# Rework of the last window of the image loop: order of the final image's gating, tables, scatters and chunk epilogues on all engines

A Trainium2 kernel in raw Bass, reviewed for correctness before it was run.

## The reference

~~~python
import numpy as np
import jax
import jax.numpy as jnp
def _softmax(x, axis=-1):
    return jax.nn.softmax(x, axis=axis)
def _gelu(x):
    return jax.nn.gelu(x, approximate=True)
def _silu(x):
    return jax.nn.silu(x)
def _sigmoid(x):
    return jax.nn.sigmoid(x)
def _layernorm(x, axis=-1, eps=1e-05):
    m = jnp.mean(x, axis=axis, keepdims=True)
    v = jnp.var(x, axis=axis, keepdims=True)
    return (x - m) / jnp.sqrt(v + eps)
def _scatter_add(tgt, idx, src, axis=0):
    return tgt.at[idx].add(src)
def _segment_sum(src, seg, n):
    return jax.ops.segment_sum(src, seg, n)
kernel_name = 'mk_vit_tower_postln_d1_tok_img256_r4_6442ec'
def setup_inputs(seed: int=0):
    np.random.seed(seed)
    _w = jnp.asarray
    def _rec_inputs():
        import jax
        import jax.numpy as jnp
        _rk = jax.random.key(seed)
        x = -0.000395706 + 0.999959 * jax.random.normal(jax.random.fold_in(_rk, 1), (32, 1, 224, 224), jnp.float32)
        return x
    x = _rec_inputs()
    def _L0_tok_setup():
        import jax, jax.numpy as jnp
        import numpy as np
        IMAGE_SIZE = 224
        PATCH_SIZE = 7
        EMBED_DIM = 64
        NUM_PATCHES = (IMAGE_SIZE // PATCH_SIZE) ** 2
        PATCH_DIM = PATCH_SIZE ** 2
        key = jax.random.key(seed)
        kx, kw, kb, kp = jax.random.split(key, 4)
        x = jax.random.normal(kx, (64, 1, IMAGE_SIZE, IMAGE_SIZE), dtype=jnp.float32)
        bound = 1.0 / np.sqrt(PATCH_DIM)
        W = jax.random.uniform(kw, (EMBED_DIM, PATCH_DIM), minval=-bound, maxval=bound, dtype=jnp.float32)
        b = jax.random.uniform(kb, (EMBED_DIM,), minval=-bound, maxval=bound, dtype=jnp.float32)
        pos = jax.random.uniform(kp, (1, NUM_PATCHES, EMBED_DIM), dtype=jnp.float32)
        return {'x': x, 'W': W, 'b': b, 'pos': pos}
    _L0_tok_all = _L0_tok_setup()
    _L0_tok_in = {k: v for k, v in _L0_tok_all.items() if k in ('W', 'b', 'pos')}
    del _L0_tok_all
    def _L0_attn_setup():
        import jax, jax.numpy as jnp
        import numpy as np
        import math
        B, S, D = (4, 1024, 64)
        key = jax.random.key(seed)
        ks = jax.random.split(key, 9)
        s = 1.0 / math.sqrt(D)
        return {'src': jax.random.normal(ks[0], (B, S, D), dtype=jnp.float32), 'Wq': jax.random.normal(ks[1], (D, D), dtype=jnp.float32) * s, 'bq': jax.random.normal(ks[2], (D,), dtype=jnp.float32) * s, 'Wk': jax.random.normal(ks[3], (D, D), dtype=jnp.float32) * s, 'bk': jax.random.normal(ks[4], (D,), dtype=jnp.float32) * s, 'Wv': jax.random.normal(ks[5], (D, D), dtype=jnp.float32) * s, 'bv': jax.random.normal(ks[6], (D,), dtype=jnp.float32) * s, 'Wo': jax.random.normal(ks[7], (D, D), dtype=jnp.float32) * s, 'bo': jax.random.normal(ks[8], (D,), dtype=jnp.float32) * s}
    _L0_attn_all = _L0_attn_setup()
    _L0_attn_in = {k: v for k, v in _L0_attn_all.items() if k in ('Wq', 'bq', 'Wk', 'bk', 'Wv', 'bv', 'Wo', 'bo')}
    del _L0_attn_all
    def _L0_ffn_setup():
        import math
        import jax, jax.numpy as jnp
        import numpy as np
        CAPACITY_FACTOR = 1.25
        key = jax.random.key(seed)
        ks = jax.random.split(key, 5)
        B, L, D, F, E = (8, 2048, 64, 256, 8)
        h = jax.random.normal(ks[0], (B, L, D), dtype=jnp.float32)
        gate_w = jax.random.normal(ks[1], (D, E), dtype=jnp.float32) * 0.02
        gate_b = jnp.zeros((E,), dtype=jnp.float32)
        w1 = jax.random.normal(ks[2], (E, D, F), dtype=jnp.float32) * (1.0 / math.sqrt(D))
        b1 = jnp.zeros((E, F), dtype=jnp.float32)
        w2 = jax.random.normal(ks[3], (E, F, D), dtype=jnp.float32) * (1.0 / math.sqrt(F))
        b2 = jnp.zeros((E, D), dtype=jnp.float32)
        return {'h': h, 'gate_w': gate_w, 'gate_b': gate_b, 'w1': w1, 'b1': b1, 'w2': w2, 'b2': b2}
    _L0_ffn_all = _L0_ffn_setup()
    _L0_ffn_in = {k: v for k, v in _L0_ffn_all.items() if k in ('gate_w', 'gate_b', 'w1', 'b1', 'w2', 'b2')}
    del _L0_ffn_all
    return {'x': x, 'L0_tok_W': _L0_tok_in['W'], 'L0_tok_b': _L0_tok_in['b'], 'L0_tok_pos': _L0_tok_in['pos'], 'L0_attn_Wq': _L0_attn_in['Wq'], 'L0_attn_bq': _L0_attn_in['bq'], 'L0_attn_Wk': _L0_attn_in['Wk'], 'L0_attn_bk': _L0_attn_in['bk'], 'L0_attn_Wv': _L0_attn_in['Wv'], 'L0_attn_bv': _L0_attn_in['bv'], 'L0_attn_Wo': _L0_attn_in['Wo'], 'L0_attn_bo': _L0_attn_in['bo'], 'L0_ffn_gate_w': _L0_ffn_in['gate_w'], 'L0_ffn_gate_b': _L0_ffn_in['gate_b'], 'L0_ffn_w1': _L0_ffn_in['w1'], 'L0_ffn_b1': _L0_ffn_in['b1'], 'L0_ffn_w2': _L0_ffn_in['w2'], 'L0_ffn_b2': _L0_ffn_in['b2']}
def reference(x, L0_tok_W, L0_tok_b, L0_tok_pos, L0_attn_Wq, L0_attn_bq, L0_attn_Wk, L0_attn_bk, L0_attn_Wv, L0_attn_bv, L0_attn_Wo, L0_attn_bo, L0_ffn_gate_w, L0_ffn_gate_b, L0_ffn_w1, L0_ffn_b1, L0_ffn_w2, L0_ffn_b2):
    import jax
    import jax.numpy as jnp
    def _L0_tok_ref(x, W, b, pos):
        import jax, jax.numpy as jnp
        import numpy as np
        IMAGE_SIZE = 224
        PATCH_SIZE = 7
        EMBED_DIM = 64
        NUM_PATCHES = (IMAGE_SIZE // PATCH_SIZE) ** 2
        PATCH_DIM = PATCH_SIZE ** 2
        B = x.shape[0]
        p = PATCH_SIZE
        n = IMAGE_SIZE // p
        patches = x.reshape(B, n, p, n, p).transpose(0, 1, 3, 2, 4).reshape(B, n * n, p * p)
        out = jnp.einsum('bnd,ed->bne', patches, W) + b + pos
        return out
    def _L0_attn_ref(src, Wq, bq, Wk, bk, Wv, bv, Wo, bo):
        import jax, jax.numpy as jnp
        import numpy as np
        import math
        B, S, D = (4, 1024, 64)
        q = src @ Wq.T + bq
        k = src @ Wk.T + bk
        v = src @ Wv.T + bv
        row_mask = (q[:, :, 0] != 0) & (k[:, :, 0] != 0)
        mask = row_mask[:, :, None]
        scale = 1.0 / math.sqrt(D)
        scores = jnp.einsum('bid,bjd->bij', q, k) * scale
        scores = jnp.where(mask, scores, jnp.float32(-1000000000.0))
        prob = jax.nn.softmax(scores, axis=-1)
        prob = jnp.where(mask, prob, 0.0)
        out = jnp.einsum('bij,bjd->bid', prob, v)
        return out @ Wo.T + bo
    def _L0_ffn_ref(h, gate_w, gate_b, w1, b1, w2, b2):
        import math
        import jax, jax.numpy as jnp
        import numpy as np
        CAPACITY_FACTOR = 1.25
        B, L, D = h.shape
        E = gate_w.shape[1]
        T = B * L
        C = max(1, math.ceil(CAPACITY_FACTOR * T / E))
        x = h.reshape(T, D)
        logits = x @ gate_w + gate_b
        probs = jax.nn.softmax(logits, axis=-1)
        idx = jnp.argmax(probs, axis=-1)
        prb = jnp.take_along_axis(probs, idx[:, None], axis=1)[:, 0]
        one_hot = jax.nn.one_hot(idx, E, dtype=jnp.float32)
        pos = (jnp.cumsum(one_hot, axis=0) * one_hot).sum(-1).astype(jnp.int32) - 1
        kept = pos < C
        pos_safe = jnp.where(kept, pos, C)
        buf = jnp.zeros((E, C, D), dtype=h.dtype).at[idx, pos_safe].set(x, mode='drop')
        hmid = jax.nn.relu(jnp.einsum('ecd,edf->ecf', buf, w1) + b1[:, None, :])
        ybuf = jnp.einsum('ecf,efd->ecd', hmid, w2) + b2[:, None, :]
        pos_g = jnp.minimum(pos, C - 1)
        y_tok = ybuf[idx, pos_g] * (prb * kept)[:, None]
        y = y_tok.reshape(B, L, D)
        y = jnp.nan_to_num(y, nan=0.0, posinf=10000.0, neginf=-10000.0)
        return y
    h = _L0_tok_ref(x, L0_tok_W, L0_tok_b, L0_tok_pos)
    h = _layernorm(h + _L0_attn_ref(h, L0_attn_Wq, L0_attn_bq, L0_attn_Wk, L0_attn_bk, L0_attn_Wv, L0_attn_bv, L0_attn_Wo, L0_attn_bo), axis=-1)
    h = _layernorm(h + _L0_ffn_ref(h, L0_ffn_gate_w, L0_ffn_gate_b, L0_ffn_w1, L0_ffn_b1, L0_ffn_w2, L0_ffn_b2), axis=-1)
    return h
_drawn_inputs = setup_inputs
def setup_inputs(seed=0):
    import zlib
    import numpy as np
    out = dict(_drawn_inputs(seed))
    spreads = {'L0_ffn_gate_b': (0.0, 0.1), 'L0_ffn_b1': (0.0, 0.8), 'L0_ffn_b2': (0.0, 0.8)}
    factors = {'L0_attn_bq': 4.446, 'L0_attn_bk': 8.0}
    for name, (base, spread) in spreads.items():
        noise = np.random.default_rng([zlib.crc32(name.encode()), seed]).standard_normal(out[name].shape)
        drawn = base * np.exp(spread * noise) if base else spread * noise
        out[name] = jnp.asarray(drawn.astype(out[name].dtype))
    for name, factor in factors.items():
        out[name] = (out[name] * factor).astype(out[name].dtype)
    return out
~~~

## The kernel before

This version passed the check below.

Parts that the change does not touch are left out, as marked.

~~~python
from contextlib import ExitStack
import numpy as np
import concourse.bass as bass
from concourse import mybir
F32 = mybir.dt.float32
F32R = mybir.dt.float32r
BF16 = mybir.dt.bfloat16
U32 = mybir.dt.uint32
ALU = mybir.AluOpType
ACT = mybir.ActivationFunctionType
AX = mybir.AxisListType
NB = 32
S = 1024
D = 64
PATCH = 49
P = 128
NT = S // P
T = NB * S
E = 8
FF = 256
CAP = -(-5 * T // (4 * E))
EPS = 1e-5
FAR = float(1 << 20)
FMAX = 3.4028235e38
ROW = D + 2
KTOK = D + 1 + PATCH
KA = D + 1
CG = D + E
GH = CG + 2
GP = D - 1 + GH
GT = CG + 1
HALF = 512
HB = FF // P
W1C = FF + 1
W2C = HB * D + HB
UNIT = 256
UT = UNIT // P
PAIRS = 2
CT = PAIRS * UT
REGION = T + UNIT
DUMMY = E * REGION
SLOTS = DUMMY + UNIT
BIG = float(1 << 19)
PACK = 1 << 19
NC = (NB * S // UNIT + E) // 4
HOST = [*range(6, NB + 1)]
INSIDE = len(HOST)
# ... lines 48 to 54 left out
IMAGE = [image_of(c) for c in range(NC)]
TABLES = sorted(set(IMAGE))
TAKEN = [4 * IMAGE.count(n) for n in TABLES]
STARTS = [sum(TAKEN[:i]) for i in range(len(TABLES))]
UNITS = sum(TAKEN)
LEFT = max(TAKEN)
LAST = IMAGE.index(NB - 1)
NBUF = 5
NOUT = 4
WIDE = (P, P, 1, E, E, NT, E, E * E, LEFT, E, E + 1)
DEEP = (KTOK, D, D, D, E, 1, KA)
def build(nc, x, posT, wqk, wide, deep, w, out):
    slots = nc.dram_tensor("slots", (SLOTS, ROW), F32, kind="Internal").ap()
    with ExitStack() as ctx:
        def sb(name, shape, dt=F32):
            return ctx.enter_context(nc.sbuf_tensor(name, shape, dt))
        def ps(name, shape):
            return ctx.enter_context(nc.psum_tensor(name, shape, F32))
        def sem(name):
            return ctx.enter_context(nc.semaphore(name))
# ... lines 75 to 125 left out
        ve = sb("ve", [P, NT])
        rstd = sb("rstd", [P, NT])
        lg = sb("lg", [P, NT, E])
        lb = sb("lb", [P, NT, E])
# ... lines 130 to 182 left out
        b_sd = sb("b_sd", [P, NT])
        sd = sb("sd", [P, NT])
        b_rs = sb("b_rs", [P, NT])
        b_o = sb("b_o", [P, NOUT, NT, D])
# ... lines 187 to 191 left out
        def flat(t):
            return t[:, :, :].rearrange("p a b -> p (a b)")
        def tiles(t, w):
            return t[:, :, 0:4 * w].rearrange("p a (t c) -> p a t c", c=w)
        def four(ap):
            return ap.rearrange("p (a t) c -> p a t c", a=2)
        def per_token(ap, n):
            return ap.unsqueeze(2).broadcast_to([P, NT, n])
        def per_column_e(ap, n):
            return ap.unsqueeze(1).broadcast_to([P, n, E])
        def per_column(ap, n):
            return ap.unsqueeze(1).broadcast_to([P, NT, n])
        def unit_rows(at):
            return slots[bass.ds(at, UNIT), :].rearrange("(p j) w -> p j w", j=UT)
        out_rows = out.rearrange("b s d -> (b s) d")
        turned = tiles(p_misc, GT)
        p_pos = p_sm[:, 1, 0:NT * E].rearrange("p (j e) -> p j e", e=E)
        p_cnt = p_sm[:, 1, NT * E:NT * E + E]
        def banks(c):
            if c < INSIDE:
                return p_misc[:, 0, :], (p_misc, p_misc), p_misc[:, 0, :]
            return p_st[:, 0, :], (p_misc, p_u), p_sm[:, 0, :]
        def back_place(c):
            return p_misc[:, 1, :] if c < INSIDE and HOST[c] < NB else p_st[:, 1, :]
        def turned_back(c):
            return back_place(c).rearrange("p (j u d) -> p u j d", j=CT, d=D)
        w_loaded = sem("w_loaded")
        x_loaded = [sem(f"x_loaded{i}") for i in range(2)]
# ... lines 220 to 251 left out
        vs_ready = sem("vs_ready")
        rstd_ready = sem("rstd_ready")
        gap_ready = sem("gap_ready")
        ex_ready = sem("ex_ready")
# ... lines 256 to 283 left out
        pool_step = sem("pool_step")
        last_sd_ready = sem("last_sd_ready")
        last_rows_ready = sem("last_rows_ready")
        POOL_SET = 2
        GS = 13
        NW = 4
        def of_parity(n, p, per):
            return (per // 2) * n + per - (per // 2) * p
        def run_windows(step, rounds):
            for b in range(-2, NB + 2):
                step(b, b % 6, lambda k: (b + k) // 3, lambda k: 0 <= b + k < NB)
            rounds()
        def chunk_of(b):
            return HOST.index(b) if b in HOST else None
        def max_place(n, j):
            return p_st if isinstance(n, int) and n == 0 and j % 2 else p_sm
        def projected(n, r):
            return p_u if n == 0 and r == 0 else p_misc
        def after(eng, s, value):
            if not isinstance(value, int) or value > 0:
# ... lines 304 to 310 left out
        PS = 2
        block = ctx.enter_context(nc.Block())
        @block.sync
        def _(sp):
# ... lines 315 to 328 left out
            def load_chunk(c):
                r = c % NBUF
                sp.wait_ge(table_ready, TABLES.index(IMAGE[c]) + 1)
                at, e = [], []
                for u in range(2 * PAIRS):
# ... lines 334 to 384 left out
            for r in range(NOUT):
                missing = 16 * UT if r == (NC - 1) % NOUT else 0
                sp.wait_ge(b_scattered[r], 16 * NT * len(range(r, NC, NOUT)) - missing)
        @block.tensor
        def _(pe):
# ... lines 390 to 416 left out
            def project(n, p, r, qk_next):
# ... lines 418 to 426 left out
                elif n == 0:
                    pe.wait_ge(lo_ready, 2)
                else:
                    pe.wait_ge(v_ready, 2 * n + 1)
                    if chunk_of(n - 1) is not None:
# ... lines 432 to 437 left out
            def max_scores(n, t, nth, j):
                if j == 0:
                    pe.wait_ge(spread_qk[t], 64 * nth + 64)
                    after(pe, shift_ready, n)
                    after(pe, pos_read, n - 2)
                after(pe, max_done, j - 1 if isinstance(n, int) and n == 0 else NT * n + j)
                for a, keys in ((0, sK[t]), (1, hi[n % 2])):
                    h = slice(a * D, (a + 1) * D)
# ... lines 446 to 476 left out
            def turn_sums(n, qk_next):
                pe.wait_ge(u_ready, n + 1)
                if qk_next:
                    pe.wait_ge(lo_ready, n + 4)
                else:
                    after(pe, v_ready, 2 * min(n + 2, NB))
                    if chunk_of(n) is not None:
# ... lines 484 to 488 left out
            def rows_turn(c):
# ... lines 490 to 494 left out
                elif c == INSIDE:
                    pe.wait_ge(exp_done, NT * NB)
                else:
                    pe.wait_ge(b_xT_ready, c)
                for j in range(CT):
# ... lines 500 to 529 left out
            def down(c):
# ... lines 531 to 537 left out
                    pe.wait_ge(b_yT_ready, c)
                for v in range(PAIRS):
                    for f in range(HB):
                        for u in range(2):
                            last = pe.matmul(place[u * D:(u + 1) * D, v * UNIT:(v + 1) * UNIT],
                                             b_w[:, r, v, u, W1C + f * D:W1C + (f + 1) * D], b_h[:, f, u, v, :],
                                             start=(f == 0), stop=(f == HB - 1))
                last.then_inc(b_y_done, 1)
            def positions(n):
                pe.wait_ge(oh_ready, n + 1)
                after(pe, tail_g, GS * n)
                pe.wait_ge(max_done, NT * min(n + 3, NB) if isinstance(n, int) else NT * n + 3 * NT)
                if n in TABLES:
                    pe.matmul(p_cnt, ones16[:, :], acc[:, :], start=True, stop=False)
                    pe.matmul(p_cnt, ones16[:, :], ohs[:, :], start=False, stop=True)
                pe.matmul(p_pos, ones16[:, :], per_column(acc[:, :], E), start=True, stop=False)
                for j in range(NT):
                    pe.matmul(p_pos[:, j:NT, :], id16[:, :],
                              oh[:, j, :].unsqueeze(1).broadcast_to([P, NT - j, E]),
                              start=False, stop=False, skip_group_check=j > 0)
                pe.matmul(p_pos, strict16[:, :], per_column(ohs[:, :], E), start=False, stop=True)\
                    .then_inc(pos_done, 1)
            def step(b, c, third, has):
                par = c % 2
                q = 1 - par
                if has(0):
                    max_turn(b, par)
                if has(-2):
                    positions(b - 2)
                if b == -1:
                    project(0, q, 0, True)
                if has(2):
                    qk_product(b + 2, par)
                for k in range(NT):
                    if has(0):
                        scores(b, par, c % 3, k)
                    if has(-1):
                        if k == 0:
                            weighted_sum(b - 1, q, 3)
                        if k == 1:
                            turn_sums(b - 1, has(2))
                    if k == 2 and has(0):
                        weighted_sum(b, par, 0, (0,))
                    m, back = chunk_of(b), chunk_of(b - 1)
                    if m is not None and k == 2:
                        rows_turn(m)
                    if back is not None and b <= NB and k == 2:
                        pe.wait_ge(t_ready, min(b, NB))
                        turn_back(back)
                    if m is not None and k in (4, 5):
                        up(m, k - 4)
                    if m is not None and k == 7:
                        down(m)
                    if has(1):
                        max_scores(b + 1, (c + 1) % 3, third(1), k)
                        if k == 6 or k == 3 and b >= 0:
                            project(b + 1, q, k // 6, has(2))
                    if has(0):
                        if k == 2:
                            weighted_sum(b, par, 0, (1,))
                        if k in (4, 5):
                            weighted_sum(b, par, 1, (k - 4,))
                        if k == 7:
                            weighted_sum(b, par, 2)
            def rounds():
                rows_turn(INSIDE)
                for c in range(INSIDE, NC):
                    up(c, 0)
                    if c == INSIDE:
                        pe.wait_ge(exp_done, NT * NB)
                    turn_back(c - 1)
                    up(c, 1)
                    if c + 1 < NC:
                        rows_turn(c + 1)
                    down(c)
                turn_back(NC - 1)
            run_windows(step, rounds)
        @block.scalar
        def _(act):
# ... lines 617 to 648 left out
            def u_copy(n):
                act.wait_ge(pv_done, 4 * n + 4)
                after(act, turn_done, n)
                act.activation(uu[:, :], flat(p_u), ACT.Copy).then_inc(u_ready, 1)
            def square(n):
                act.wait_ge(uc_ready, n + 1)
                after(act, vs_ready, n)
                act.activation(sq[:, :, :], uc[:, :, 0:D], ACT.Square).then_inc(sq_ready, 1)
            def last_deviation():
                act.wait_ge(vs_ready, NB)
                act.activation(sd[:, :], vs[:, :], ACT.Sqrt, bias=b_eps[:, 0:1], scale=1.0 / D)\
                    .then_inc(last_sd_ready, 1)
            def gate_exp(n):
                act.wait_ge(gap_ready, n + 1)
# ... lines 663 to 698 left out
                act.wait_ge(b_c_ready, c + 1)
                if c >= 1:
                    act.wait_ge(b_vs_ready, c)
                act.activation(b_sq[:, :, :], b_c[:, :, :], ACT.Square).then_inc(b_sq_ready, 1)
            def deviation(c):
                act.wait_ge(b_vs_ready, c + 1)
                if c >= 1:
                    act.wait_ge(b_rs_ready, c)
                act.activation(b_sd[:, :], b_vs[:, :], ACT.Sqrt, bias=b_eps[:, 0:1], scale=1.0 / D)\
                    .then_inc(b_sd_ready, 1)
            def step(b, c, third, has):
                par = c % 2
                q = 1 - par
                m, back, done = chunk_of(b), chunk_of(b - 1), chunk_of(b - 2)
                if has(2):
                    qk_high(b + 2, par, c % 3, third(0))
                if m is not None:
                    rows_beside(m)
                for k in range(NT):
                    if k == 1 and has(-1):
                        u_copy(b - 1)
                    if k == 1 and has(3):
                        split_high(b + 3)
                    if done is not None and b <= NB and k == 2:
                        deviation(done)
                    if has(0):
                        exponent(b, k)
                    if m is not None and k == 2:
                        xT_copy(m)
                    if k == 5 and b == NB:
                        last_deviation()
                    if m is not None and k in (4, 5):
                        rectify(m, k - 4)
                    if k == 3 and has(-1):
                        square(b - 1)
                    if k == 7 and has(-1):
                        gate_exp(b - 1)
                    if k in (3, 6) and has(1):
                        v_copy(b + 1, q, k // 6)
                if m is not None:
                    sums_copy(m)
                if back is not None and b <= NB:
                    squares(back)
            def rounds():
                rows_beside(INSIDE)
                xT_copy(INSIDE)
                for c in range(INSIDE, NC):
                    deviation(c - 2)
                    rectify(c, 0)
                    if c + 1 < NC:
                        rows_beside(c + 1)
                    rectify(c, 1)
                    if c + 1 < NC:
                        xT_copy(c + 1)
                    sums_copy(c)
                    squares(c - 1)
                deviation(NC - 2)
                squares(NC - 1)
                deviation(NC - 1)
            run_windows(step, rounds)
        @block.vector
        def _(dve):
            links = [1]
# ... lines 762 to 835 left out
            TS = 3
            def attend(n, p):
                def step(i, ins):
                    ins.then_inc(tail_v, 1)
# ... lines 840 to 842 left out
                after(dve, uc_ready, n)
                dve.reciprocal(rs[:, :].rearrange("p (a t) -> p a t", a=2), turned[:, :, :, GT - 1])
                step(1, dve.tensor_scalar(kz[:, :], hh[:, p, :, GH - 1], 0.0, None, ALU.not_equal))
                step(2, dve.scalar_tensor_tensor(out=mk[:, :], in0=hh[:, p, :, GH - 2], scalar=0.0,
                                                 in1=kz[:, :], op0=ALU.not_equal, op1=ALU.mult))
                step(3, dve.tensor_tensor(rm[:, :], rs[:, :], mk[:, :], ALU.mult))
                dve.tensor_tensor(four(tt[:, :, :]), turned[:, :, :, 0:CG],
                                  four(per_token(rm[:, :], CG)), ALU.mult).then_inc(t_ready, 1)
            def last_residual():
                dve.wait_ge(t_ready, NB)
                dve.wait_ge(pool_step, PS * (NB - 1))
                dve.wait_ge(sq_ready, NB - 1)
                dve.tensor_tensor(uc[:, :, :], tt[:, :, :], hh[:, (NB - 1) % 2, :, 0:CG], ALU.add)\
                    .then_inc(uc_ready, 1)
            def last_rows():
                p = (NB - 1) % 2
                dve.wait_ge(scattered[p], of_parity(NB - 3, p, 16 * NT))
                dve.tensor_tensor(rows[:, p, :, 0:D], uc[:, :, 0:D], per_token(rstd[:, :], D), ALU.mult)
                dve.tensor_scalar(rows[:, p, :, D + 1], rows[:, p, :, D + 1], float(2 * S), None, ALU.add)\
                    .then_inc(last_rows_ready, 1)
            def sum_squares(n):
                dve.wait_ge(sq_ready, n + 1)
                after(dve, rstd_ready, n)
                dve.tensor_reduce(vs[:, :], sq[:, :, :], AX.X, ALU.add).then_inc(vs_ready, 1)
            def gate_step(n, i, ins):
                ins.then_inc(tail_g, 1)
                dve.wait_ge(tail_g, GS * n + i)
            def gate_logits(n):
                dve.wait_ge(rstd_ready, n + 1)
                gate_step(n, 1, dve.tensor_tensor(lg[:, :, :], uc[:, :, D:CG],
                                                  per_token(rstd[:, :], E), ALU.mult))
                gate_step(n, 2, dve.tensor_tensor(lb[:, :, :], lg[:, :, :],
                                                  per_column(c_gb[:, :], E), ALU.add))
                gate_step(n, 3, dve.tensor_reduce(lm[:, :], lb[:, :, :], AX.X, ALU.max))
            def gate_gaps(n):
                after(dve, ex_ready, n)
                dve.tensor_tensor(ld[:, :, :], lb[:, :, :], per_token(lm[:, :], E), ALU.subtract)\
# ... lines 880 to 884 left out
                gate_step(n, 5, dve.tensor_reduce(pm[:, :], pri[:, :, :], AX.X, ALU.max))
            def gate_choice(n):
                gate_step(n, 6, dve.tensor_tensor(oh[:, :, :], pri[:, :, :], per_token(pm[:, :], E),
                                                  ALU.is_equal))
                with nc.allow_low_precision("counts up to 8"):
                    dve.tensor_reduce(ohs[:, :], oh[:, :, :].rearrange("p j e -> p e j"), AX.X, ALU.add)\
                        .then_inc(oh_ready, 1)
            def probability(n, p):
                dve.wait_ge(ex_ready, n + 1)
                gate_step(n, 7, dve.tensor_reduce(se[:, :], ex[:, :, :], AX.X, ALU.add))
                dve.reciprocal(pr[:, :], se[:, :])
            steps = [0]
            def table(ins):
# ... lines 898 to 900 left out
            def count_rows():
                table(dve.tensor_tensor(t_cnt[:, :], p_cnt, c_base[:, :], ALU.add))
            def full_units(n):
                last = n == TABLES[-1]
                if last:
                    table(dve.tensor_scalar(t_up[:, :], t_cnt[:, :], float(UNIT - 1), None, ALU.add))
                ends = t_up if last else t_cnt
                table(dve.tensor_scalar(t_f[:, :], ends[:, :], -UNIT, None, ALU.bitwise_and))
                table(dve.tensor_tensor(t_av[:, :], t_f[:, :], c_next[:, 0:E], ALU.subtract))
# ... lines 910 to 913 left out
                table(dve.tensor_reduce(t_c[:, 1:E + 1], t_cum[:, :, :], AX.X, ALU.add))
            def past_experts(n):
                k = TAKEN[TABLES.index(n)]
                table(dve.tensor_tensor(t_ge[:, 0:k, :], c_unit[:, 0:k].unsqueeze(2).broadcast_to([P, k, E]),
                                        per_column_e(t_c[:, 1:E + 1], k), ALU.is_ge))
                begin, end = (t_s, t_cnt) if n == TABLES[-1] else (c_next, t_f)
                table(dve.tensor_tensor(t_da[:, :], begin[:, 1:E + 1], end[:, :], ALU.subtract))
            def name_units(n):
                i = TABLES.index(n)
                k, at = TAKEN[i], STARTS[i]
                table(dve.scalar_tensor_tensor(out=t_rd[:, 0:k, :], in0=per_column_e(t_da[:, :], k), scalar=float(PACK),
# ... lines 925 to 928 left out
            def name_last(n):
                i = TABLES.index(n)
                k, at = TAKEN[i], STARTS[i]
                table(dve.tensor_reduce(t_e[:, 0:k], t_ge[:, 0:k, :], AX.X, ALU.add))
# ... lines 933 to 938 left out
                dve.scalar_tensor_tensor(out=tab[:, at:at + k], in0=t_ex[:, 0:k], scalar=float(PACK),
                                         in1=t_rc[:, 0:k], op0=ALU.mult, op1=ALU.add).then_inc(table_ready, 1)
            def take_units(n):
                rows_taken = float(UNIT * TAKEN[TABLES.index(n)])
                table(dve.tensor_scalar(t_m[:, :], t_c[:, :], rows_taken, None, ALU.min))
                table(dve.tensor_tensor(t_x[:, :], t_m[:, 1:E + 1], t_m[:, 0:E], ALU.subtract))
                table(dve.tensor_tensor(c_next[:, 0:E], c_next[:, 0:E], t_x[:, :], ALU.add))
            def slot_index(n, p):
                dve.wait_ge(pos_done, n + 1)
                if n in TABLES:
                    count_rows()
                gate_step(n, 8, dve.scalar_tensor_tensor(out=kp[:, :, :], in0=p_pos, scalar=float(CAP),
# ... lines 951 to 956 left out
                gate_step(n, 11, dve.tensor_reduce(kept[:, :], kp[:, :, :], AX.X, ALU.add))
                after(dve, scattered[p], of_parity(n - 2, p, 16 * NT) if n >= 2 else 0)
                dve.tensor_tensor(rows[:, p, :, D], kept[:, :], pr[:, :], ALU.mult).then_inc(prob_ready, 1)
                gate_step(n, 12, dve.tensor_copy(idx[:, p, :], si[:, :]))
                with nc.allow_low_precision("counts up to 256"):
                    gate_step(n, 13, dve.tensor_tensor(acc[:, :], acc[:, :], ohs[:, :], ALU.add))
            def weigh(c):
                r = c % NBUF
                dve.wait_ge(b_back_done, c + 1)
                if c >= 1:
                    dve.wait_ge(b_num_ready, c)
                dve.tensor_tensor(b_p[:, :, :].rearrange("p (u j) d -> p u j d", u=2), turned_back(c),
                                  b_in[:, r, :, :, D].unsqueeze(3).broadcast_to([P, 2, CT, D]), ALU.mult)\
                    .then_inc(b_p_ready, 1)
            def finite(c):
                dve.wait_ge(b_p_ready, c + 1)
                dve.tensor_scalar(b_fin[:, :, :], b_p[:, :, :], 0.0, 0.0, ALU.mult, ALU.is_equal)
                dve.tensor_scalar(b_pos[:, :, :], b_p[:, :, :], 0.0, 1e4, ALU.max, ALU.min)
            def to_numbers(c):
                if c >= 1:
                    dve.wait_ge(b_u_ready, c)
# ... lines 978 to 982 left out
                dve.copy_predicated(b_n[:, :, :], b_fin[:, :, :], b_p[:, :, :]).then_inc(b_num_ready, 1)
            def residual_sum(c):
                r, o = c % NBUF, c % NOUT
                dve.wait_ge(b_num_ready, c + 1)
                if c >= NOUT:
                    dve.wait_ge(b_scattered[o], 16 * NT * (c // NOUT))
                dve.tensor_copy(b_ix[:, o, :].rearrange("p (u j) -> p u j", u=2), b_in[:, r, :, :, D + 1])
                dve.tensor_tensor(b_u[:, :, :].rearrange("p (u j) d -> p u j d", u=2),
                                  b_n[:, :, :].rearrange("p (u j) d -> p u j d", u=2), b_in[:, r, :, :, 0:D], ALU.add)\
                    .then_inc(b_u_ready, 1)
                dve.wait_ge(b_u_ready, c + 1)
                dve.tensor_reduce(b_mu[:, :], b_u[:, :, :], AX.X, ALU.add).then_inc(b_mu_ready, 1)
            def centre(c):
                dve.wait_ge(b_mu_ready, c + 1)
                dve.tensor_scalar(b_mm[:, :], b_mu[:, :], 1.0 / D, None, ALU.mult).then_inc(b_mm_ready, 1)
                dve.wait_ge(b_mm_ready, c + 1)
                if c >= 1:
                    dve.wait_ge(b_o_ready, c)
                dve.tensor_tensor(b_c[:, :, :], b_u[:, :, :], per_token(b_mm[:, :], D), ALU.subtract)\
                    .then_inc(b_c_ready, 1)
            def sum_of_squares(c):
                dve.wait_ge(b_sq_ready, c + 1)
                if c >= 1:
                    dve.wait_ge(b_sd_ready, c)
                dve.tensor_reduce(b_vs[:, :], b_sq[:, :, :], AX.X, ALU.add).then_inc(b_vs_ready, 1)
            def scaled(c):
                dve.wait_ge(b_sd_ready, c + 1)
                dve.reciprocal(b_rs[:, :], b_sd[:, :]).then_inc(b_rs_ready, 1)
                dve.wait_ge(b_rs_ready, c + 1)
                dve.tensor_tensor(b_o[:, c % NOUT, :, :], b_c[:, :, :], per_token(b_rs[:, :], D), ALU.mult)\
                    .then_inc(b_o_ready, 1)
            def step(b, c, third, has):
                par = c % 2
                q = 1 - par
                m, back, done = [chunk_of(b - i) if b <= NB else None for i in range(3)]
                inside = m is not None or back is not None
                if has(0):
                    shift(b, par)
                if has(-2):
                    probability(b - 2, par)
                    slot_index(b - 2, par)
                if has(2):
                    qk_low(b + 2, par, c % 3, third(0))
                for j in range(NT):
                    if j == 1 and inside and has(-1):
                        attend(b - 1, q)
                    if back is not None and j == 2:
                        weigh(back)
                    if has(1):
                        row_max(b + 1, q, j)
                    if j == 1 and not inside and has(-1):
                        attend(b - 1, q)
                    if j == 1 and b == NB:
                        last_residual()
                    if b - 2 in TABLES[:-1]:
                        if j == 1:
                            full_units(b - 2)
                        if j == 2:
                            past_experts(b - 2)
                        if j == 3:
                            name_units(b - 2)
                        if j == 4:
                            take_units(b - 2)
                    if j == (0 if has(0) else 3) and has(3):
                        split_low(b + 3)
                    if has(-1):
                        if j == 3:
                            sum_squares(b - 1)
                        if j == 5 and b == NB:
                            dve.wait_ge(last_sd_ready, 1)
                            dve.reciprocal(rstd[:, :], sd[:, :]).then_inc(rstd_ready, 1)
                        if j == 5:
                            gate_logits(b - 1)
                        if j == 6:
                            gate_gaps(b - 1)
                        if j == 7:
                            gate_choice(b - 1)
                        if j == 7 and b == NB:
                            last_rows()
                    if done is not None:
                        if j == 0:
                            sum_of_squares(done)
                        if j == 2:
                            scaled(done)
                    if back is not None:
                        if j == 3:
                            finite(back)
                        if j == 4:
                            to_numbers(back)
                        if j == 5:
                            residual_sum(back)
                        if j == 6:
                            centre(back)
                if b - 2 == TABLES[-1]:
                    full_units(b - 2)
                    past_experts(b - 2)
                    name_last(b - 2)
            def rounds():
                for c in range(INSIDE - 1, NC):
                    sum_of_squares(c - 1)
                    weigh(c)
                    finite(c)
                    scaled(c - 1)
                    to_numbers(c)
                    residual_sum(c)
                    centre(c)
                sum_of_squares(NC - 1)
                scaled(NC - 1)
            run_windows(step, rounds)
        @block.gpsimd
        def _(pool):
            pool.memset(free[:, :, :], 0.0).then_inc(pool_set, 1)
            pool.wait_ge(pool_set, 1)
            pool.memset(free[:, :, D + 1:ROW], FAR).then_inc(pool_set, 1)
            pool.wait_ge(w_loaded, 16 * NW)
            pool.wait_ge(const_set, 2)
            for p in range(2):
                pool.tensor_scalar(rows[:, p, :, D + 1], c_tok[:, :], float((p - 2) * S), None, ALU.add)\
                    .then_inc(pool_set, 1)
            pool.wait_ge(pool_set, 4)
            def residual(n, p):
                wait_apart(pool, t_ready, n + 1)
                wait_apart(pool, v_ready, 2 * n + 2)
                wait_apart(pool, oh_ready, n)
# ... lines 1107 to 1112 left out
            def norm_root(n):
                wait_apart(pool, vs_ready, n + 1)
                counted(n, 1, pool.tensor_scalar(ve[:, :], vs[:, :], 1.0 / D, EPS, ALU.mult, ALU.add))
                pool.tensor_tensor(rstd[:, :], ve[:, :], c_half[:, :], ALU.pow).then_inc(rstd_ready, 1)
            def norm_rows(n, p):
                pool.wait_ge(rstd_ready, n + 1)
                if n >= 2:
                    pool.wait_ge(scattered[p], of_parity(n - 2, p, 16 * NT))
                pool.tensor_tensor(rows[:, p, :, 0:D], uc[:, :, 0:D], per_token(rstd[:, :], D), ALU.mult)
                counted(n, 2, pool.tensor_scalar(rows[:, p, :, D + 1], rows[:, p, :, D + 1], float(2 * S), None,
                                                 ALU.add))
            def scatter(n, p, tiles):
                if 0 in tiles:
                    wait_apart(pool, prob_ready, n + 1)
                    wait_apart(pool, tail_g, GS * n + GS)
                    if n == NB - 1:
                        pool.wait_ge(last_rows_ready, 1)
                    else:
                        wait_apart(pool, pool_step, PS * n + 2)
                for j in tiles:
                    pool.indirect_dma_start(slots, bass.IndirectOffsetOnAxis(ap=idx[:, p, j:j + 1], axis=0),
                                            rows[:, p, j, :], None, bounds_check=SLOTS - 1,
                                            oob_is_err=False).then_inc(scattered[p], 16)
            def spread_out(c, tiles=range(NT)):
                o = c % NOUT
                pool.wait_ge(b_o_ready, c + 1)
                if c == LAST and 0 in tiles:
                    for i in range(NOUT):
                        pool.wait_ge(b_scattered[i], 16 * NT * len(range(i, LAST, NOUT)))
                for j in tiles:
                    pool.indirect_dma_start(out_rows, bass.IndirectOffsetOnAxis(ap=b_ix[:, o, j:j + 1], axis=0),
                                            b_o[:, o, j, :], None, bounds_check=T - 1,
                                            oob_is_err=False).then_inc(b_scattered[o], 16)
            def step(b, c, third, has):
                par = c % 2
                full = has(0)
                done = chunk_of(b - 2) if b <= NB else None
                if done is not None:
                    if b == NB:
                        scatter(b - 2, par, range(NT))
                        spread_out(done)
                        return
                    scatter(b - 2, par, range(4))
                    residual(b - 1, 1 - par)
                    scatter(b - 2, par, range(4, NT))
                    norm_root(b - 1)
                    spread_out(done, range(5))
                    norm_rows(b - 1, 1 - par)
                    spread_out(done, range(5, NT))
                    return
                if has(-2):
                    scatter(b - 2, par, range(6 if full else 4))
                if has(-1):
                    residual(b - 1, 1 - par)
                if has(-2):
                    scatter(b - 2, par, range(6, NT) if full else range(4, 6))
                if has(-1):
                    norm_root(b - 1)
                    norm_rows(b - 1, 1 - par)
                if has(-2) and not full:
                    scatter(b - 2, par, range(6, NT))
            def rounds():
                for c in range(INSIDE - 2, NC - 1):
                    spread_out(c)
                spread_out(NC - 1, range(NT - UT))
            run_windows(step, rounds)
_INS = ["x", "posT", "wqk", "wide", "deep", "w"]
def kernel(x, L0_tok_W, L0_tok_b, L0_tok_pos, L0_attn_Wq, L0_attn_bq, L0_attn_Wk, L0_attn_bk, L0_attn_Wv,
           L0_attn_bv, L0_attn_Wo, L0_attn_bo, L0_ffn_gate_w, L0_ffn_gate_b, L0_ffn_w1, L0_ffn_b1,
           L0_ffn_w2, L0_ffn_b2):
# ... lines 1183 to 1186 left out
    def columns(a):
        return a.reshape(*a.shape[:-1], P, NT).swapaxes(-1, -2).reshape(a.shape)
    patches = np.asarray(x).reshape(NB, n, 7, n, 7).transpose(0, 2, 4, 1, 3).reshape(NB, PATCH, S)
    wq, wk = np.asarray(L0_attn_Wq), np.asarray(L0_attn_Wk)
# ... lines 1191 to 1193 left out
    def all_rows(a):
        a = np.asarray(a, f).reshape(-1)
        return np.broadcast_to(a, (P, a.size))
    first = REGION * np.arange(E) + UNIT
    sumcol = np.zeros((P, 1), f)
# ... lines 1199 to 1221 left out
    for name in _INS:
        a = np.ascontiguousarray(arrays[name])
        given[f"in_{name}"] = a
        args.append(nc.dram_tensor(f"in_{name}", a.shape, mybir.dt.from_np(a.dtype), kind="ExternalInput").ap())
    out = nc.dram_tensor("out_0", (NB, S, D), F32, kind="ExternalOutput").ap()
    build(nc, *args, out)
    r = run_bass_kernel_spmd(nc, [given], core_ids=[0])
    return r.results[0]["out_0"]
~~~

## The change

The change shortens the tail between the last image's attention and the remaining expert rounds. In the window `b == NB` the vector engine runs a dedicated `last_step` that puts the final image's normalisation, gating, slot indices and unit tables ahead of the chunk epilogue. The tensor engine issues `positions(NB - 1)` in that same window, the scalar engine moves the last square, deviation and gate exponent earlier, and the gpsimd queue sends the last image's slot rows between two parts of a chunk's output scatter. The window `b = NB + 1` then has nothing left to do on the vector and gpsimd queues.

~~~diff
--- before.py
+++ after.py
@@ -561,9 +561,9 @@
                 par = c % 2
                 q = 1 - par
                 if has(0):
                     max_turn(b, par)
-                if has(-2):
+                if has(-2) and b <= NB:
                     positions(b - 2)
                 if b == -1:
                     project(0, q, 0, True)
                 if has(2):
@@ -585,8 +585,10 @@
                         pe.wait_ge(t_ready, min(b, NB))
                         turn_back(back)
                     if m is not None and k in (4, 5):
                         up(m, k - 4)
+                    if k == 5 and b == NB:
+                        positions(NB - 1)
                     if m is not None and k == 7:
                         down(m)
                     if has(1):
                         max_scores(b + 1, (c + 1) % 3, third(1), k)
@@ -722,17 +724,18 @@
                     if done is not None and b <= NB and k == 2:
                         deviation(done)
                     if has(0):
                         exponent(b, k)
+                    if k == 2 and b == NB:
+                        square(NB - 1)
+                        last_deviation()
                     if m is not None and k == 2:
                         xT_copy(m)
-                    if k == 5 and b == NB:
-                        last_deviation()
                     if m is not None and k in (4, 5):
                         rectify(m, k - 4)
-                    if k == 3 and has(-1):
+                    if k == 3 and has(-1) and b < NB:
                         square(b - 1)
-                    if k == 7 and has(-1):
+                    if k == (4 if b == NB else 7) and has(-1):
                         gate_exp(b - 1)
                     if k in (3, 6) and has(1):
                         v_copy(b + 1, q, k // 6)
                 if m is not None:
@@ -1010,18 +1013,51 @@
                 dve.reciprocal(b_rs[:, :], b_sd[:, :]).then_inc(b_rs_ready, 1)
                 dve.wait_ge(b_rs_ready, c + 1)
                 dve.tensor_tensor(b_o[:, c % NOUT, :, :], b_c[:, :, :], per_token(b_rs[:, :], D), ALU.mult)\
                     .then_inc(b_o_ready, 1)
+            def last_step(par, back, done):
+                n = NB - 1
+                q = 1 - par
+                sum_of_squares(done)
+                attend(n, q)
+                last_residual()
+                full_units(n - 1)
+                sum_squares(n)
+                scaled(done)
+                past_experts(n - 1)
+                dve.wait_ge(last_sd_ready, 1)
+                dve.reciprocal(rstd[:, :], sd[:, :]).then_inc(rstd_ready, 1)
+                gate_logits(n)
+                gate_gaps(n)
+                gate_choice(n)
+                last_rows()
+                weigh(back)
+                name_units(n - 1)
+                take_units(n - 1)
+                probability(n, q)
+                slot_index(n, q)
+                full_units(n)
+                past_experts(n)
+                name_last(n)
+                finite(back)
+                to_numbers(back)
+                residual_sum(back)
+                centre(back)
             def step(b, c, third, has):
                 par = c % 2
                 q = 1 - par
                 m, back, done = [chunk_of(b - i) if b <= NB else None for i in range(3)]
                 inside = m is not None or back is not None
                 if has(0):
                     shift(b, par)
+                if b > NB:
+                    return
                 if has(-2):
                     probability(b - 2, par)
                     slot_index(b - 2, par)
+                if b == NB:
+                    last_step(par, back, done)
+                    return
                 if has(2):
                     qk_low(b + 2, par, c % 3, third(0))
                 for j in range(NT):
                     if j == 1 and inside and has(-1):
@@ -1031,10 +1067,8 @@
                     if has(1):
                         row_max(b + 1, q, j)
                     if j == 1 and not inside and has(-1):
                         attend(b - 1, q)
-                    if j == 1 and b == NB:
-                        last_residual()
                     if b - 2 in TABLES[:-1]:
                         if j == 1:
                             full_units(b - 2)
                         if j == 2:
@@ -1047,19 +1081,14 @@
                         split_low(b + 3)
                     if has(-1):
                         if j == 3:
                             sum_squares(b - 1)
-                        if j == 5 and b == NB:
-                            dve.wait_ge(last_sd_ready, 1)
-                            dve.reciprocal(rstd[:, :], sd[:, :]).then_inc(rstd_ready, 1)
                         if j == 5:
                             gate_logits(b - 1)
                         if j == 6:
                             gate_gaps(b - 1)
                         if j == 7:
                             gate_choice(b - 1)
-                        if j == 7 and b == NB:
-                            last_rows()
                     if done is not None:
                         if j == 0:
                             sum_of_squares(done)
                         if j == 2:
@@ -1072,12 +1101,8 @@
                         if j == 5:
                             residual_sum(back)
                         if j == 6:
                             centre(back)
-                if b - 2 == TABLES[-1]:
-                    full_units(b - 2)
-                    past_experts(b - 2)
-                    name_last(b - 2)
             def rounds():
                 for c in range(INSIDE - 1, NC):
                     sum_of_squares(c - 1)
                     weigh(c)
@@ -1149,10 +1174,14 @@
                 done = chunk_of(b - 2) if b <= NB else None
                 if done is not None:
                     if b == NB:
                         scatter(b - 2, par, range(NT))
-                        spread_out(done)
+                        spread_out(done, range(2))
+                        scatter(b - 1, 1 - par, range(NT))
+                        spread_out(done, range(2, NT))
                         return
+                if b > NB:
+                    return
                     scatter(b - 2, par, range(4))
                     residual(b - 1, 1 - par)
                     scatter(b - 2, par, range(4, NT))
                     norm_root(b - 1)
~~~

## The check

The check is the build for the chip, then a run in the instruction-level simulator with its race detector on. The run must end, and the outputs must be finite and agree with the reference within bounds. The ways it can end:

A. it passes
B. a data race: two accesses to the same memory (SBUF, PSUM or DRAM) that nothing orders, a PSUM bank conflict among them
C. a semaphore race: a wait that different increments can meet, or an increment or clear that is not ordered with a wait and can change what the wait sees
D. deadlock or hang: instructions wait on each other for ever, whether the build finds the cycle, the simulator stops, or the run times out
E. NaN or inf turns up in an output or on the way
F. wrong values: finite, but they differ from the reference by more than the check allows
G. a read of memory that was never written or still holds another tile's data, or an access out of bounds
H. the build refuses the kernel: no space, an operand or instruction that the hardware rules do not allow, or a check of the builder such as low-precision accumulation
I. the chip stops the program with an error

## The review, before the run

**Constants.** `HOST` is 6..32, so `INSIDE` is 27. `NC` is (128 + 8) // 4 = 34 and `NOUT` is 4. Windows run from b = -2 to 33.

**Gpsimd `step`, the place that deserves the least trust.** The new lines `if b > NB:` / `return` stand at the outer indentation, between the `if b == NB:` block and the old body of `if done is not None:`. That old body is indented one level deeper:

- `scatter(b - 2, par, range(4))`
- `residual(...)`
- `spread_out(done, range(5))`
- `norm_rows(...)`
- `spread_out(done, range(5, NT))`

It now belongs to `if b > NB:` and follows its `return`, so it is unreachable. Python accepts this.

For b = 8..31, `done` is 0..23 and `b == NB` is false. Control falls to the general path, which scatters slot rows and runs `residual`, `norm_root` and `norm_rows`, but has no `spread_out`. The calls that remain are `spread_out(24)` at b = 32 and chunks 25..33 in `rounds`. Nothing stores chunks 0..23.

**Counts of `b_scattered`.** Only `spread_out` increments it, 16 * NT = 128 per full chunk. `residual_sum(c)` on the vector engine has `if c >= NOUT: dve.wait_ge(b_scattered[o], 16 * NT * (c // NOUT))`.

- For c = 0..3 there is no wait.
- For c = 4, o = 0, the wait is `b_scattered[0] >= 128`. Before the change `spread_out(0)` at b = 8 met it.
- Now the first increment of `b_scattered[0]` comes from chunk 24 at b = 32, which itself waits `b_o_ready >= 25`.

Chunk 4 is `back` at b = 11, so the vector engine stops there at j = 5, after `gate_logits(10)`. `gate_gaps(10)` and `gate_choice(10)` follow in its stream and never run, so `gap_ready` and `oh_ready` stay at 10.

- The scalar engine stops in `gate_exp(10)`, waiting for `gap_ready` 11.
- The tensor engine cannot pass `positions(10)`, which waits for `oh_ready` 11.
- Gpsimd finishes at most `norm_rows(10)`, then waits for `prob_ready` 11 in `scatter(10)`.

The cycle is closed: the vector engine needs a gpsimd scatter at b = 32, and gpsimd needs vector results from b = 11 and b = 12. The final wait of the sync engine on `b_scattered[0]` asks for 9 * 128 = 1152 and could only ever see 384.

**Anything earlier than b = 11.** At b = 8..11 gpsimd takes the path that already ran at b = 2..7. `scatter`, `residual`, `norm_root` and `norm_rows` keep their own waits, so moving tiles 4 and 5 ahead of `residual` adds no unordered access. Dropping `spread_out` removes accesses to `b_o` and `b_ix`. The first reuse of a `b_ix` or `b_o` slot is the guarded one that hangs, so no race or stale read comes first.

**The last window, taken alone.**

- Scalar and vector: `sum_of_squares(24)` precedes `deviation(24)`. `sum_squares(31)` follows `square(31)`, and `last_deviation` follows `vs_ready` 32. No cycle.
- `positions(31)` at k = 5 needs `oh_ready` 32, from `gate_choice`, which precedes `weigh` and `slot_index`. Safe.
- `gate_exp(31)` at k = 4 comes after `rectify(26, 0)`, fed by `up(26, 0)`. `ex_ready` 32 arrives before `probability(31)` needs it. Safe.
- Gpsimd at b = 32 scatters image 30, part of chunk 24, then image 31. Each has its own semaphore wait, and b = 33 has nothing left. Safe.
- `full_units(n - 1)` and `name_units(n - 1)` assume that 30 is in `TABLES`. `image_of` is not shown. The bound of at most eight partial units suggests image c + 2, which includes 30. If it did not, `TABLES.index(30)` would raise while building.

**Shapes, dtypes, numerics.** No operand changes. The work is only reordered or, by the dead block, dropped.

Chances: A 1%, B 1%, C 1%, D 94%, E 0%, F 1%, G 1%, H 1%, I 0%.

Forecast: D

## The result

The version deadlocked.

~~~text
DeadlockException: Deadlock detected!
simulate(): machine quiescent with 34 timeline(s) still parked — deadlock:
  core 0 I-10462: parked on SemWait { wait: SyncWait { sync_type: semaphore, id: 141, ant_name: Some("gap_ready"), wait_mode: sem_ge_imm, wait_value: Some(11), wait_reg: None }, receive_overhead_ns: 4 }
  core 0 I-13496: parked on SemWait { wait: SyncWait { sync_type: semaphore, id: 173, ant_name: Some("b_scattered0"), wait_mode: sem_ge_imm, wait_value: Some(128), wait_reg: None }, receive_overhead_ns: 7 }
  core 0 I-13497: parked on DeviceAcquire { device: Engine { engine: DVE, component: WAIT_STAGE }, role: OTHER, parts: DeviceParts { mask: 65535, mode: 0 } }
  core 0 I-13499: parked on DeviceAcquire { device: Engine { engine: DVE, component: WAIT_STAGE }, role: OTHER, parts: DeviceParts { mask: 65535, mode: 0 } }
  core 0 I-13501: parked on DeviceAcquire { device: Engine { engine: DVE, component: WAIT_STAGE }, role: OTHER, parts: DeviceParts { mask: 65535, mode: 0 } }
  core 0 I-13503: parked on DeviceAcquire { device: Engine { engine: DVE, component: WAIT_STAGE }, role: OTHER, parts: DeviceParts { mask: 65535, mode: 0 } }
  core 0 I-13505: parked on DeviceAcquire { device: Engine { engine: DVE, component: WAIT_STAGE }, role: OTHER, parts: DeviceParts { mask: 65535, mode: 0 } }
  core 0 I-13507: parked on DeviceAcquire { device: Engine { engine: DVE, component: WAIT_STAGE }, role: OTHER, parts: DeviceParts { mask: 65535, mode: 0 } }
  core 0 I-13509: parked on DeviceAcquire { device: Engine { engine: DVE, component: WAIT_STAGE }, role: OTHER, parts: DeviceParts { mask: 65535, mode: 0 } }
  core 0 I-16762: parked on SemWait { wait: SyncWait { sync_type: semaphore, id: 146, ant_name: Some("prob_ready"), wait_mode: sem_ge_imm, wait_value: Some(11), wait_reg: None }, receive_overhead_ns: 8 }
  core 0 I-5786: parked on DeviceAcquire { device: Engine { engine: PE, component: WAIT_STAGE }, role: OTHER, parts: DeviceParts { mask: 65535, mode: 0 } }
  core 0 I-5786: parked on SemWait { wait: SyncWait { sync_type: semaphore, id: 126, ant_name: Some("max_done"), wait_mode: sem_ge_imm, wait_value: Some(103), wait_reg: None }, receive_overhead_ns: 29 }
  core 0 I-5787: parked on DeviceAcquire { device: Engine { engine: PE, component: WAIT_STAGE }, role: OTHER, parts: DeviceParts { mask: 65535, mode: 0 } }
  core 0 I-5789: parked on DeviceAcquire { device: Engine { engine: PE, component: WAIT_STAGE }, role: OTHER, parts: DeviceParts { mask: 65535, mode: 0 } }
[cut]
~~~

## The repair

A later version passed the same check. Against the failing version:

~~~diff
--- before.py
+++ after.py
@@ -1164,29 +1164,29 @@
                 if c == LAST and 0 in tiles:
                     for i in range(NOUT):
                         pool.wait_ge(b_scattered[i], 16 * NT * len(range(i, LAST, NOUT)))
                 for j in tiles:
                     pool.indirect_dma_start(out_rows, bass.IndirectOffsetOnAxis(ap=b_ix[:, o, j:j + 1], axis=0),
                                             b_o[:, o, j, :], None, bounds_check=T - 1,
                                             oob_is_err=False).then_inc(b_scattered[o], 16)
             def step(b, c, third, has):
                 par = c % 2
+                if b > NB:
+                    return
                 full = has(0)
-                done = chunk_of(b - 2) if b <= NB else None
+                done = chunk_of(b - 2)
                 if done is not None:
                     if b == NB:
                         scatter(b - 2, par, range(NT))
                         spread_out(done, range(2))
                         scatter(b - 1, 1 - par, range(NT))
                         spread_out(done, range(2, NT))
                         return
-                if b > NB:
-                    return
                     scatter(b - 2, par, range(4))
                     residual(b - 1, 1 - par)
                     scatter(b - 2, par, range(4, NT))
                     norm_root(b - 1)
                     spread_out(done, range(5))
                     norm_rows(b - 1, 1 - par)
                     spread_out(done, range(5, NT))
                     return
                 if has(-2):
~~~

## Which parts matter

Each of these was run through the same check:

- only the part of the repair at lines 1173 to 1174 (from `full = has(0)`) of the failing version: deadlocked, as before
- only the part of the repair at lines 1182 to 1183 (from `if b > NB:`) of the failing version: failed with a data race ("RaceCondition: Single-core race (core 0) / WRITE(slots) without proper synchronization with prior op WRITE(slots) that updates scattered1 to 1936, but this WRITE only waited on scattered1 >= 1920. Both are SDMA packets (numbered per (queue, engine) ring, over the whole run, in the order their producers registered them): prior is packet #442 on SWDGE queue 0 (qPoolDynamic) engine 0; current is packet #456 on SWDGE queue 0 (qPoolDynamic) engine 0: same ring (engine 0), but no packet from #442 up to (not including) #456 carries DMB or WB, and a bit on the l")

## Why

The fault is in the gpsimd `step`. The change put `if b > NB:` / `return` at the outer indentation, between the `if b == NB:` block and the rest of the body of `if done is not None:`. That rest kept its deeper indentation. It runs from `scatter(b - 2, par, range(4))` to `spread_out(done, range(5, NT))` and its own `return`. It now belongs to `if b > NB:` and stands after that block's `return`, so no trip reaches it.

With `HOST` = 6..32, `done` is 0..23 for b = 8..31. In those windows `b == NB` and `b > NB` are both false. The code falls to the general path, which scatters slot rows and runs `residual`, `norm_root` and `norm_rows`, but has no `spread_out`. Chunks 0..23 are never stored, and `spread_out` is the only increment of `b_scattered` in the code shown.

**The stop.**
- **Vector engine.** `residual_sum(c)` first waits on `b_scattered` at c = 4: slot 0, value 16 * 8 * 1 = 128. Chunk 4 is `back` at b = 11, and `residual_sum` runs at j = 5. This is the parked `b_scattered0` wait for 128. Later in its stream stand `row_max(12, q, 6)`, `gate_gaps(10)` at j = 6, and `slot_index(10, ...)` at b = 12.
- **Scalar engine.** At b = 11, k = 7, `gate_exp(10)` waits for `gap_ready` 11, which `gate_gaps(10)` would give.
- **Tensor engine.** It waits for `max_done` 103. In `max_scores` the value is `NT * n + j`, and 8 * 12 + 7 = 103, so this is image 12 at k = 7 of b = 11. It needs the `row_max` that stands after the vector engine's stop.
- **Gpsimd.** Having finished b = 11, it waits in `scatter(10)` at b = 12 for `prob_ready` 11, which comes from `slot_index(10, ...)`.

The first increment of `b_scattered[0]` left in the code is `spread_out(24)` at b = 32, far behind gpsimd's own stop. Vector waits for gpsimd's b = 32, and gpsimd waits for vector's b = 12.

**What cures it.** Removing the two lines at 1182 to 1183 puts the body back under `if done is not None:`. The other part alone, which moves the return to the top but leaves the old one in place, deadlocked as before.

Removing them alone is not enough. It got past the deadlock and then failed with a race on `slots`. Without a return at b = 33, `done` is `None`, `has(-2)` is true for image 31, and the general path scatters image 31 a second time. The change already scatters it at b = 32.

The numbers fit. `of_parity(29, 1, 128)` is 1920, the wait in `last_rows`, and 1936 is one DMA more, the first tile of image 31. From packet #442 to #456 is 14. That matches seven further tiles, six stores of `spread_out(done, range(2, NT))` and the first repeated tile, if each DMA puts one packet on that ring.

So the early `if b > NB:` / `return` is the second half of the cure: it removes the duplicate write rather than hiding it. Dropping `if b <= NB else None` from `done` changes nothing once the return comes first. Nothing in the changes to the vector, scalar or tensor streams needed repair, since the later version passed with them as they were.

Moving the two lines to just after the whole `if done is not None:` block should also serve (not run).

## On a chip

It would hang on a chip too: the vector queue waits for a semaphore value that the gpsimd queue would supply only after its own wait for the vector queue. This rests on the code and on the Trainium skill's page "Debugging Trainium Hangs", which names unsatisfiable semaphore waits as a cause of kernel hangs; no chip run is shown.

## The review in hindsight

The review was right, and the deciding step was reading the indentation of unchanged lines around an inserted one: "It now belongs to `if b > NB:` and follows its `return`, so it is unreachable." It then counted `b_scattered[0]` against `residual_sum(4)` and placed the stop at b = 11. The tool's `b_scattered0` 128, `gap_ready` 11 and `prob_ready` 11 are the values it derived.

One detail names a later stop than the run shows. It says "The tensor engine cannot pass `positions(10)`, which waits for `oh_ready` 11." The tensor engine does not get that far. `positions(10)` is at b = 12, and the parked wait is `max_done` 103. In `max_scores` that is `NT * n + j` with n = 12 and j = 7, at b = 11. Since `row_max(b + 1, q, j)` for j = 6 stands after `residual_sum(4)` in the vector stream, the code shown already pointed to the earlier stop, though the body of `row_max` is left out. The forecast does not depend on it.

## What to carry to other kernels

When a patch inserts a dedented `if ...: return` inside a nested block, re-read the unchanged lines below it: in Python they can silently join the new block and become unreachable. Then list each semaphore those lines increment and find the first wait that now lacks its count. When work moves to an earlier loop trip, check also that the trip where it used to run no longer does it; here removing the misplaced return alone brought back a second scatter of the same rows and a race.
